# A change to a kernel

A Trainium2 kernel in raw Bass. Each change is traced through the code before it is run; then its result is given, and at the end why.

## The inputs

The reference program's inputs, by name, type and shape:

~~~text
x: float32 [16, 128, 128]
ctx_1024: float32 [16, 128, 128]
L0_xattn_igate_w: float32 [8, 384]
L0_xattn_igate_b: float32 [8]
L0_xattn_fgate_w: float32 [8, 384]
L0_xattn_fgate_b: float32 [8]
L0_xattn_ln_scale: float32 [128]
L0_ffn_k0: bool [256, 512]
L0_ffn_k1: bool [512, 512]
L0_ffn_k2: bool [512, 128]
L0_ffn_s0: float32 []
L0_ffn_s1: float32 []
L0_ffn_s2: float32 []
~~~

## The kernel

This version passes the check below.

~~~python
from contextlib import ExitStack
import concourse.bass as bass
from concourse import mybir
F32 = mybir.dt.float32
F16 = mybir.dt.float16
BF16 = mybir.dt.bfloat16
U8 = mybir.dt.uint8
ALU = mybir.AluOpType
ACT = mybir.ActivationFunctionType
B, S, D = 16, 128, 128
NH = 8
DH = D // NH
GB = 4
NG = B // GB
FG = 2
NF = B // FG
FFN_LAG = 5
SLOTS = B + FFN_LAG + 2
F = 512
FT = F // 128
FU = 2
ACT_HEADS = 2
FB = 3
LAST = 2 * FT // FU
VW = 32
ONE = DH
TOK = FG * S
XR = 3 * GB
LN_EPS = 1e-5
EPS = 1e-6
LOWEST = -3.0e38
DIRECT = GB
NEVER = 1e30
QK_SCALE = 1.0 / DH ** 0.5
X2_SCALE = 2.0 ** 12
W0_SCALE = 2.0 ** -4
W1_SCALE = 2.0 ** -9
OUT_SCALE = 8.0 / (X2_SCALE * W0_SCALE * W1_SCALE)
def ffn_of_slot(n):
    f, r = divmod(n - FFN_LAG, FG)
    early, late = (([(f - 1, 3)], [(f, 0), (f, 1)]), ([(f - 1, LAST)], [(f, 2)]))[r]
    return tuple([(i, m) for i, m in part if 0 <= i < NF] for part in (early, late))
SUMS = [at for n in range(SLOTS) for part in ffn_of_slot(n) for at in part]
HIDDEN_SUMS = [at for at in SUMS if at[1] < LAST]
def sums_to(f, m):
    return SUMS.index((f, m)) + 1
def hidden_to(f, m):
    return HIDDEN_SUMS.index((f, m)) + 1
def xattn_ffn(nc, x, ctx_in, igate_w, igate_b, fgate_w, fgate_b, ln_scale, k0, k1, k2, s0, s1, s2, running_max, out):
    with ExitStack() as stack:
        def sb(name, shape, dt=F32):
            return stack.enter_context(nc.sbuf_tensor(name, shape, dt))
        def ps(name, shape, dt=F32):
            return stack.enter_context(nc.psum_tensor(name, shape, dt))
        def sem(name):
            return stack.enter_context(nc.semaphore(name))
        ident = sb("ident", [128, 128])
        ident16 = sb("ident16", [128, 128], F16)
        gate_rows = sb("gate_rows", [2 * NH, 3 * D])
        wq = sb("wq", [128, 2, VW])
        wkv = sb("wkv", [128, 2, VW])
        bias_in = sb("bias_in", [NH, 2])
        gate_b = sb("gate_b", [128, 2])
        lns = sb("lns", [128, D])
        ident_b = sb("ident_b", [128, 128], BF16)
        above = sb("above", [128, S], BF16)
        minus_half = sb("minus_half", [128, 1])
        s_in = sb("s_in", [128, 3])
        s_work = sb("s_work", [128, 8])
        k0_in = sb("k0_in", [128, 2, F], U8)
        k1_in = sb("k1_in", [128, FT, F], U8)
        k2_in = sb("k2_in", [128, FT, D], U8)
        w0 = sb("w0", [128, F], F16)
        w1 = sb("w1", [128, FT, F], F16)
        w2 = sb("w2", [128, FT, D], F16)
        xs = sb("xs", [128, B, D])
        cs_in = sb("cs_in", [128, B, D])
        vals = sb("vals", [128, 2, GB, NH, VW])
        xn = sb("xn", [128, 2 * GB, D])
        st_q = sb("st_q", [128, GB, 6])
        mv_q = sb("mv_q", [128, GB, 2])
        ve_q = sb("ve_q", [128, GB])
        rs_q = sb("rs_q", [128, GB])
        qcT = sb("qcT", [128, 2, GB, 2, S])
        q_heads = sb("q_heads", [128, 2, GB, NH // 2, S])
        f_min = sb("f_min", [128, S])
        f_abs = sb("f_abs", [128, S])
        f_exp = sb("f_exp", [128, S])
        f_ln = sb("f_ln", [128, S])
        cumf = sb("cumf", [128, S])
        a_row = sb("a_row", [128, S])
        max_row = sb("max_row", [128, 2, S])
        m_row = sb("m_row", [128, S])
        aT = sb("aT", [128, 2, GB, VW])
        em = sb("em", [128, 2, GB, VW])
        maxb = sb("maxb", [128, 2, GB, NH, S])
        dmat = sb("dmat", [128, 2, NH, S])
        cmat = sb("cmat", [128, 2, NH, S])
        oT = sb("oT", [128, 2, 2, S])
        den = sb("den", [128, 2, NH])
        hatt = sb("hatt", [128, 2, D])
        st_h = sb("st_h", [128, 2, 6])
        mv_h = sb("mv_h", [128, 2, 2])
        ve_h = sb("ve_h", [128, 2])
        rs_h = sb("rs_h", [128, 2])
        hsc = sb("hsc", [128, 2, D])
        x1 = sb("x1", [128, XR, D])
        st_x = sb("st_x", [128, 2, 6])
        mv_x = sb("mv_x", [128, 2, 2])
        ve_x = sb("ve_x", [128, 2])
        rs_x = sb("rs_x", [128, 2])
        x2 = sb("x2", [128, 2, D])
        x2p = sb("x2p", [128, 2, 2, D], F16)
        x2T = sb("x2T", [128, 2, 2, TOK], F16)
        h1 = sb("h1", [128, FT, 2, TOK], F16)
        h2 = sb("h2", [128, FT, 2, TOK], F16)
        outb = sb("outb", [128, 2, FG, D])
        pG = ps("pG", [128, 4, S])
        pS = ps("pS", [128, NH, S])
        pO = ps("pO", [128, 4, S])
        pX = ps("pX", [128, 2 * TOK], F32)
        pF = [ps(f"pF{i}", [128, 2, TOK], F32) for i in range(FB)]
        ctx_loaded = [sem(f"ctx_loaded{g}") for g in range(NG)]
        x_loaded = [sem(f"x_loaded{g}") for g in range(NG)]
        gatew_loaded = sem("gatew_loaded")
        ffnw_loaded = sem("ffnw_loaded")
        ffns_loaded = sem("ffns_loaded")
        lns_loaded = sem("lns_loaded")
        ident_ready = sem("ident_ready")
        consts_ready = sem("consts_ready")
        q_heads_cleared = [sem(f"q_heads_cleared{p}") for p in range(2)]
        cleared = sem("cleared")
        gatew_turned = sem("gatew_turned")
        gatew_ready = sem("gatew_ready")
        ffns_ready = sem("ffns_ready")
        w02_ready = sem("w02_ready")
        w1_ready = sem("w1_ready")
        q_stats = sem("q_stats")
        q_rstd = sem("q_rstd")
        xn_ready = sem("xn_ready")
        vals_ready = sem("vals_ready")
        turned = sem("turned")
        turned_out = sem("turned_out")
        gates_ready = sem("gates_ready")
        f_min_ready = sem("f_min_ready")
        f_ln_ready = sem("f_ln_ready")
        max_ready = sem("max_ready")
        a_ready = sem("a_ready")
        m_ready = sem("m_ready")
        am_turned = sem("am_turned")
        aT_ready = sem("aT_ready")
        am_taken = sem("am_taken")
        am_ready = sem("am_ready")
        max_stored = sem("max_stored")
        masked = sem("masked")
        max_spread = [[sem(f"max_spread{p}{j}") for j in range(GB)] for p in range(2)]
        heads_spread = [sem(f"heads_spread{p}") for p in range(2)]
        scores_ready = sem("scores_ready")
        exp_ready = sem("exp_ready")
        direct_spread = sem("direct_spread")
        c_ready = sem("c_ready")
        pv_ready = sem("pv_ready")
        oT_ready = sem("oT_ready")
        o_turned = sem("o_turned")
        o_read = sem("o_read")
        h_stats = sem("h_stats")
        h_centre = sem("h_centre")
        h_rstd = sem("h_rstd")
        x_stats = sem("x_stats")
        x_rstd = sem("x_rstd")
        x1_ready = sem("x1_ready")
        x2_ready = sem("x2_ready")
        x2_high = sem("x2_high")
        x2_low = sem("x2_low")
        x2_turned = sem("x2_turned")
        x2T_ready = sem("x2T_ready")
        ffn_sums = sem("ffn_sums")
        ffn_high = sem("ffn_high")
        ffn_low = sem("ffn_low")
        out_ready = sem("out_ready")
        out_stored = [sem(f"out_stored{p}") for p in range(2)]
        dve_own = sem("dve_own")
        act_own = sem("act_own")
        pool_own = sem("pool_own")
        def group_rows(dram, g):
            return dram[GB * g:GB * (g + 1)].rearrange("b s d -> s b d")
        def ffn_place(f, m):
            return pF[SUMS.index((f, m)) % FB][:, :]
        def direct_place(n, half):
            bank = 2 * (n % 2) + half
            if bank == FB:
                return pX[:, :].rearrange("p (h s) -> p h s", s=S)
            return pF[bank][:, :].rearrange("p a (h s) -> p (a h) s", s=S)
        def turn_place(g, part):
            if g == 1:
                return pS[:, 0:4] if part == 1 else pS[:, 4:8]
            return pG[:, :]
        def am_place(g):
            return pO[:, 2:4] if g == 0 else pG[:, 2:4]
        x2_turn = pX[:, :].bitcast(F16).rearrange("p (w e t) -> p w e t", w=2, e=2)
        def hidden(f, m, part):
            tile = FU * m % FT
            return (h1 if m < LAST // 2 else h2)[:, tile:tile + FU, part]
        def spread_head(queue, g, h):
            queue.dma_start(q_heads[DH * h:DH * (h + 1), g % 2, :, h % 4],
                            qcT[DH * h:DH * (h + 1), g % 2, :, 0]).then_inc(heads_spread[g % 2], 16)
        def store(sp, f):
            sp.wait_ge(out_ready, f + 1)
            sp.dma_start(out[FG * f:FG * (f + 1)].rearrange("b s d -> s b d"),
                         outb[:, f % 2]).then_inc(out_stored[f % 2], 16)
        block = stack.enter_context(nc.Block())
        @block.sync
        def _(sp):
            def load_x(g):
                sp.dma_start(xs[:, GB * g:GB * (g + 1)], group_rows(x, g)).then_inc(x_loaded[g], 16)
            def load_ctx(g):
                sp.dma_start(cs_in[:, GB * g:GB * (g + 1)], group_rows(ctx_in, g)).then_inc(ctx_loaded[g], 16)
            load_x(0)
            for n, bias in enumerate((igate_b, fgate_b)):
                sp.dma_start(bias_in[:, n:n + 1], bias.rearrange("(h a) -> h a", a=1)).then_inc(gatew_loaded, 16)
            load_x(1)
            load_ctx(1)
            for k_dram, k_in in ((k0, k0_in), (k1, k1_in), (k2, k2_in)):
                sp.dma_start(k_in[:, :, :], k_dram.rearrange("(c p) n -> p c n", p=128)).then_inc(ffnw_loaded, 16)
            load_x(2)
            def spread_heads(g):
                sp.wait_ge(q_heads_cleared[g % 2], 1)
                if g >= 2:
                    sp.wait_ge(scores_ready, 2 * GB * (g - 1))
                sp.wait_ge(turned_out, 2 * (g + 1))
                for h in range(ACT_HEADS if g == 0 else 0, NH):
                    spread_head(sp, g, h)
            spread_heads(0)
            load_x(3)
            load_ctx(2)
            load_ctx(3)
            spread_heads(1)
            for g in range(1, NG):
                p = g % 2
                sp.wait_ge(max_ready, g + 1)
                sp.dma_start(running_max[g], max_row[:, p, :]).then_inc(max_stored, 16)
                sp.wait_ge(max_stored, 16 * g)
                if g >= 3:
                    sp.wait_ge(exp_ready, GB * (g - 1))
                for j in range(GB):
                    sp.dma_start(maxb[:, p, j], running_max[g:g + 1, 32 * j:32 * j + NH].broadcast_to(
                        [128, NH, S])).then_inc(max_spread[p][j], 16)
                if g + 1 < NG:
                    spread_heads(g + 1)
            for f in range(NF):
                store(sp, f)
            for p in range(2):
                sp.wait_ge(out_stored[p], 16 * (NF // 2))
        @block.tensor
        def _(pe):
            def turn(g, part):
                if part == 1:
                    pe.wait_ge(ctx_loaded[g], 16)
                    if g >= 2:
                        pe.wait_ge(am_taken, g)
                else:
                    pe.wait_ge(xn_ready, GB * (g + 1))
                    if g != 1:
                        pe.wait_ge(turned_out, 2 * g + 1)
                for n in range(GB * g, GB * (g + 1)):
                    last = pe.transpose(turn_place(g, part)[:, n % GB], cs_in[:, n] if part == 1 else xn[:, n % (2 * GB)], ident[:, :])
                last.then_inc(turned, 1)
            def gates(g):
                if g == 0:
                    pe.wait_ge(gatew_ready, 1)
                pe.wait_ge(turned_out, 2 * (g + 1))
                for n in range(2):
                    for part, w in enumerate((wq, wkv)):
                        for j in range(GB):
                            last = pe.matmul(pG[32 * j:32 * j + VW, n], w[:, n, :], qcT[:, g % 2, j, part],
                                             start=(part == 0), stop=(part == 1))
                last.then_inc(gates_ready, 1)
            def turn_a(g):
                pe.wait_ge(a_ready, g + 1)
                if g >= 1:
                    pe.wait_ge(am_taken, g)
                pe.transpose(am_place(g)[:, 0], a_row[:, :], ident[:, :]).then_inc(am_turned, 1)
            def turn_m(g):
                pe.wait_ge(m_ready, g + 1)
                if g == 0:
                    pe.wait_ge(aT_ready, 1)
                pe.transpose(am_place(g)[:, 1], m_row[:, :], ident[:, :]).then_inc(am_turned, 1)
            def bar(n):
                if n >= 2:
                    pe.wait_ge(exp_ready, n - 1)
                for half in range(2):
                    pe.matmul(direct_place(n, half), ident_b[:, :], above[:, :].unsqueeze(1).broadcast_to([128, 4, S]),
                              start=True, stop=False)
            def spread_max(batches, half):
                pe.wait_ge(max_ready, 1)
                for i in range(4):
                    h = 4 * half + i
                    for n in batches:
                        rows = slice(32 * n, 32 * (n + 1))
                        last = pe.matmul(direct_place(n, half)[:, i],
                                         ident[rows, 32 * n + h:32 * n + h + 1].broadcast_to([32, 128]),
                                         max_row[rows, 0], start=False, stop=(i == 3))
                last.then_inc(direct_spread, 1)
            def bar_and_spread(n):
                bar(n)
                for half in range(2):
                    spread_max((n,), half)
            def scores(n):
                g, j = divmod(n, GB)
                if n == 0:
                    pe.wait_ge(turned_out, 4)
                if j == 0:
                    pe.wait_ge(heads_spread[g % 2], 16 * NH * (g // 2 + 1))
                for half in range(2):
                    if n >= 1:
                        pe.wait_ge(c_ready, 2 * (n - 1) + half + 1)
                    rows = slice(64 * half, 64 * (half + 1))
                    pe.matmul(pS[:, 4 * half:4 * half + 4].rearrange("p h s -> p (h s)"), qcT[rows, g % 2, j, 1],
                              q_heads[rows, g % 2, j].rearrange("p h s -> p (h s)"),
                              start=True, stop=True).then_inc(scores_ready, 1)
            def weigh(n):
                pe.wait_ge(vals_ready, n + 1)
                if n == 0:
                    pe.wait_ge(am_taken, 1)
                else:
                    pe.wait_ge(o_read, n)
                for half in range(2):
                    pe.wait_ge(c_ready, 2 * n + half + 1)
                    for i in range(4):
                        h = 4 * half + i
                        last = pe.matmul(pO[32 * i:32 * i + VW, half], vals[:, n // GB % 2, n % GB, h],
                                         cmat[:, n % 2, h], start=True, stop=True)
                last.then_inc(pv_ready, 1)
            def turn_o(n):
                pe.wait_ge(oT_ready, n + 1)
                for half in range(2):
                    last = pe.transpose(pO[:, 2 + half], oT[:, n % 2, half], ident[:, :])
                last.then_inc(o_turned, 1)
            def turn_x2(n):
                f, j = divmod(n, FG)
                if j == 0 and f >= 2:
                    pe.wait_ge(x2T_ready, f - 1)
                pe.wait_ge(x2_high, n + 1)
                pe.wait_ge(x2_low, n + 1)
                for part in range(2):
                    last = pe.transpose(x2_turn[:, f % 2, part, S * j:S * (j + 1)], x2p[:, n % 2, part], ident16[:, :])
                last.then_inc(x2_turned, 1)
            def ffn(f, m):
                at = SUMS.index((f, m))
                if at >= FB:
                    f_before, m_before = SUMS[at - FB]
                    if m_before == LAST:
                        pe.wait_ge(out_ready, f_before + 1)
                    else:
                        pe.wait_ge(ffn_low, hidden_to(f_before, m_before))
                bank = ffn_place(f, m)
                if m == LAST:
                    for j in range(FG):
                        for k in range(FT):
                            if j == 0 and k % FU == 0:
                                pe.wait_ge(ffn_low, hidden_to(f, LAST // 2 + k // FU))
                            for part in range(2):
                                last = pe.matmul(bank[:, 0, D * j:D * (j + 1)], h2[:, k, part, S * j:S * (j + 1)],
                                                 w2[:, k], start=(k == 0 and part == 0),
                                                 stop=(k == FT - 1 and part == 1))
                    last.then_inc(ffn_sums, 1)
                    return
                for u in range(FU):
                    tile = (FU * m + u) % FT
                    columns = slice(128 * tile, 128 * (tile + 1))
                    if m < LAST // 2:
                        if m == 0:
                            pe.wait_ge(w02_ready, 2)
                            pe.wait_ge(x2T_ready, f + 1)
                        for part in range(2):
                            last = pe.matmul(bank[:, u], w0[:, columns], x2T[:, f % 2, part],
                                             start=(part == 0), stop=(part == 1))
                    else:
                        pe.wait_ge(w1_ready, 2)
                        for k in range(FT):
                            if u == 0 and k % FU == 0:
                                pe.wait_ge(ffn_low, hidden_to(f, k // FU))
                            for part in range(2):
                                last = pe.matmul(bank[:, u], w1[:, k, columns], h1[:, k, part],
                                                 start=(k == 0 and part == 0), stop=(k == FT - 1 and part == 1))
                last.then_inc(ffn_sums, 1)
            def keep_busy(products):
                for _ in range(products):
                    pe.matmul(pF[FB - 1][:, 0, 0:128], ident[:, :], ident[:, :], start=True, stop=True)
            pe.wait_ge(ident_ready, 1)
            keep_busy(8)
            pe.wait_ge(consts_ready, 1)
            pe.wait_ge(gatew_loaded, 16 * 4)
            for part in range(3):
                last = pe.transpose(pF[0][0:D, 0, 2 * NH * part:2 * NH * (part + 1)], gate_rows[:, D * part:D * (part + 1)],
                                    ident[0:2 * NH, 0:2 * NH])
            for j in range(GB):
                last = pe.matmul(pF[0][32 * j:32 * j + VW, 0, 6 * NH:6 * NH + 2], ident[0:NH, 0:VW], bias_in[:, :], start=True, stop=True)
            last.then_inc(gatew_turned, 1)
            turn(0, 1)
            keep_busy(8)
            turn(0, 0)
            keep_busy(2)
            gates(0)
            turn(1, 1)
            keep_busy(4)
            bar(0)
            bar(1)
            turn(1, 0)
            turn_a(0)
            spread_max((0, 1), 0)
            spread_max((0, 1), 1)
            turn_m(0)
            gates(1)
            scores(0)
            bar_and_spread(2)
            for n in range(SLOTS):
                g, k = divmod(n, GB)
                prepare = n < B and g + 1 < NG
                early, late = ffn_of_slot(n)
                if prepare and k == 0 and n > 0:
                    gates(g + 1)
                if 0 < n < B:
                    scores(n)
                if prepare and (k == 1 and g > 0):
                    turn_a(g + 1)
                    turn_m(g + 1)
                if k == 3 and g + 2 < NG:
                    turn(g + 2, 1)
                if 0 <= n - 1 < B:
                    weigh(n - 1)
                if n == 1:
                    turn_a(1)
                    turn_m(1)
                if 0 <= n - 4 < B:
                    turn_x2(n - 4)
                if k == 3 and g + 2 < NG:
                    turn(g + 2, 0)
                for f, m in early:
                    ffn(f, m)
                if 0 <= n - 1 < B:
                    turn_o(n - 1)
                if n == 1:
                    bar_and_spread(3)
                for f, m in late:
                    ffn(f, m)
        @block.scalar
        def _(act):
            own = [0]
            def step(ins):
                own[0] += 1
                ins.then_inc(act_own, 1)
                act.wait_ge(act_own, own[0])
            def turn_out(g, part):
                act.wait_ge(turned, 2 * g + 2 - part)
                if part == 1 and g >= 2:
                    act.wait_ge(scores_ready, 2 * GB * (g - 1))
                act.copy(qcT[:, g % 2, :, part], turn_place(g, part)).then_inc(turned_out, 1)
            def gate_logs(g):
                act.wait_ge(f_min_ready, g + 1)
                step(act.activation(f_abs[:, :], pG[:, 1], ACT.Abs, bias=gate_b[:, 1:2]))
                step(act.activation(f_exp[:, :], f_abs[:, :], ACT.Exp, scale=-1.0))
                act.activation(f_ln[:, :], f_exp[:, :], ACT.Ln, bias=1.0).then_inc(f_ln_ready, 1)
            def ffn_weights_1(part):
                act.wait_ge(ffns_ready, 1)
                act.wait_ge(ffnw_loaded, 16 * 3)
                rows = slice(2 * part, 2 * part + 2)
                act.activation(w1[:, rows, :], k1_in[:, rows, :], ACT.Identity, bias=s_work[:, 6:7],
                               scale=s_work[:, 5:6]).then_inc(w1_ready, 1)
            def em_row(g):
                return em[:, g % 2].rearrange("p j h -> p (j h)")
            def take_a(g):
                act.wait_ge(am_turned, 1 if g == 0 else 2 * g + 2)
                act.copy(aT[:, g % 2].rearrange("p j h -> p (j h)"), am_place(g)[:, 0]).then_inc(aT_ready, 1)
            def take_m(g):
                act.wait_ge(am_turned, 2 * g + 2)
                if g >= 2:
                    act.wait_ge(o_read, GB * (g - 1))
                act.activation(em_row(g), am_place(g)[:, 1], ACT.Exp, scale=-1.0).then_inc(am_taken, 1)
            def em_guard(g):
                act.wait_ge(am_taken, g + 1)
                act.activation(em_row(g), em_row(g), ACT.Copy, bias=EPS).then_inc(am_ready, 1)
            def decay(n, heads):
                if n >= B:
                    return
                g, j = divmod(n, GB)
                if n < DIRECT:
                    act.wait_ge(direct_spread, 2 * max(n - 1, 0) + heads[0] // 4 + 1)
                if heads[0] == 0:
                    act.wait_ge(aT_ready, g + 1)
                    if n >= DIRECT:
                        act.wait_ge(masked, n - DIRECT + 1)
                    if n >= 2:
                        act.wait_ge(c_ready, 2 * (n - 1))
                for h in heads:
                    source = direct_place(n, h // 4)[:, h % 4] if n < DIRECT else maxb[:, g % 2, j, h]
                    last = act.activation(dmat[:, n % 2, h], source, ACT.Exp,
                                          bias=aT[:, g % 2, j, h:h + 1], scale=-1.0)
                if heads[-1] == NH - 1:
                    last.then_inc(exp_ready, 1)
            def take_o(n):
                act.wait_ge(pv_ready, n + 1)
                if n >= 2:
                    act.wait_ge(o_turned, n - 1)
                act.copy(oT[:, n % 2], pO[:, 0:2]).then_inc(oT_ready, 1)
            def x2_take_high(n):
                act.wait_ge(x2_ready, n + 1)
                if n >= 2:
                    act.wait_ge(x2_turned, n - 1)
                act.copy(x2p[:, n % 2, 0], x2[:, n % 2]).then_inc(x2_high, 1)
            def high(f, m):
                if m == LAST:
                    return
                act.wait_ge(ffn_sums, sums_to(f, m))
                act.activation(hidden(f, m, 0), ffn_place(f, m), ACT.Relu).then_inc(ffn_high, 1)
            act.preload_act_table_set("natural_log_exp_and_others")
            act.dma_start(cs_in[:, 0:GB], group_rows(ctx_in, 0)).then_inc(ctx_loaded[0], 16)
            act.dma_start(gate_rows[0:NH, :], igate_w).then_inc(gatew_loaded, 16)
            act.dma_start(gate_rows[NH:2 * NH, :], fgate_w).then_inc(gatew_loaded, 16)
            act.dma_start(lns[:, :], ln_scale.rearrange("(a d) -> a d", a=1).broadcast_to([128, D])).then_inc(lns_loaded, 16)
            for i, s in enumerate((s0, s1, s2)):
                act.dma_start(s_in[:, i:i + 1], s.rearrange("(a d) -> a d", a=1).broadcast_to([128, 1])).then_inc(ffns_loaded, 16)
            act.wait_ge(consts_ready, 1)
            turn_out(0, 1)
            turn_out(0, 0)
            for h in range(ACT_HEADS):
                if h == 0:
                    act.wait_ge(q_heads_cleared[0], 1)
                    act.wait_ge(turned_out, 2)
                spread_head(act, 0, h)
            gate_logs(0)
            turn_out(1, 1)
            turn_out(1, 0)
            take_a(0)
            decay(0, range(NH // 2))
            decay(0, range(NH // 2, NH))
            take_m(0)
            em_guard(0)
            gate_logs(1)
            for n in range(SLOTS):
                g, k = divmod(n, GB)
                prepare = n < B and g + 1 < NG
                for f, m in ffn_of_slot(n - 1)[1]:
                    high(f, m)
                if prepare and k == 0 and n > 0:
                    gate_logs(g + 1)
                if prepare and k == 1 and g > 0:
                    take_a(g + 1)
                    take_m(g + 1)
                    em_guard(g + 1)
                if k == 3 and g + 2 < NG:
                    turn_out(g + 2, 1)
                if 0 <= n - 1 < B:
                    take_o(n - 1)
                if k == 3 and g + 2 < NG:
                    turn_out(g + 2, 0)
                if n == 2:
                    take_a(1)
                    take_m(1)
                    em_guard(1)
                for half in range(2):
                    decay(n + 1, range(4 * half, 4 * half + 4))
                for f, m in ffn_of_slot(n)[0]:
                    high(f, m)
                if 0 <= n - 3 < B:
                    x2_take_high(n - 3)
                if n in (1, 2):
                    ffn_weights_1(n - 1)
        @block.vector
        def _(dve):
            own = [0]
            def mark(ins):
                own[0] += 1
                ins.then_inc(dve_own, 1)
                return own[0]
            def step(ins):
                dve.wait_ge(dve_own, mark(ins))
            def q_statistics(n):
                if n >= B:
                    return None
                if n % GB == 0:
                    dve.wait_ge(x_loaded[n // GB], 16)
                return mark(dve.bn_stats(st_q[:, n % GB], xs[:, n]))
            def q_moments(n, stats):
                if n >= B:
                    return
                dve.wait_ge(dve_own, stats)
                if n >= GB:
                    dve.wait_ge(q_rstd, n - GB + 1)
                dve.bn_aggr(mv_q[:, n % GB], st_q[:, n % GB]).then_inc(q_stats, 1)
            def norm_q(n):
                if n >= B:
                    return
                dve.wait_ge(q_rstd, n + 1)
                dve.wait_ge(q_stats, n + 1)
                if n >= 2 * GB and n % GB == 0:
                    dve.wait_ge(turned, 2 * (n // GB - 1))
                dve.tensor_scalar(xn[:, n % (2 * GB)], xs[:, n], mv_q[:, n % GB, 0:1], rs_q[:, n % GB:n % GB + 1],
                                  ALU.subtract, ALU.mult).then_inc(xn_ready, 1)
            def forget_min(g):
                dve.wait_ge(gates_ready, g + 1)
                dve.tensor_scalar(f_min[:, :], pG[:, 1], gate_b[:, 1:2], 0.0, ALU.add, ALU.min).then_inc(f_min_ready, 1)
            def gate_scans(g):
                dve.wait_ge(f_ln_ready, g + 1)
                dve.wait_ge(f_min_ready, g + 1)
                step(dve.tensor_tensor_scan(cumf[:, :], f_min[:, :], f_ln[:, :], 0.0, ALU.add, ALU.subtract))
                if g >= 1:
                    dve.wait_ge(am_turned, 2 * g)
                dve.scalar_tensor_tensor(out=a_row[:, :], in0=pG[:, 0], scalar=gate_b[:, 0:1], in1=cumf[:, :],
                                         op0=ALU.add, op1=ALU.subtract).then_inc(a_ready, 1)
                dve.wait_ge(a_ready, g + 1)
                if g == 2:
                    dve.wait_ge(direct_spread, 6)
                if g >= 3:
                    dve.wait_ge(max_stored, 16 * (g - 2))
                dve.tensor_tensor_scan(max_row[:, g % 2], a_row[:, :], a_row[:, :], LOWEST,
                                       ALU.max, ALU.max).then_inc(max_ready, 1)
                dve.wait_ge(max_ready, g + 1)
                dve.tensor_tensor(m_row[:, :], cumf[:, :], max_row[:, g % 2], ALU.add).then_inc(m_ready, 1)
            def make_c(n):
                dve.wait_ge(exp_ready, n + 1)
                if n >= 2:
                    dve.wait_ge(pv_ready, n - 1)
                for half in range(2):
                    part = slice(4 * half, 4 * half + 4)
                    dve.wait_ge(scores_ready, 2 * n + half + 1)
                    dve.scalar_tensor_tensor(out=cmat[:, n % 2, part].rearrange("p h s -> p (h s)"),
                                             in0=pS[:, part].rearrange("p h s -> p (h s)"), scalar=QK_SCALE,
                                             in1=dmat[:, n % 2, part].rearrange("p h s -> p (h s)"),
                                             op0=ALU.mult, op1=ALU.mult).then_inc(c_ready, 1)
            def by_head(n):
                return pO[:, 2:4].rearrange("p a (i v) -> p (a i) v", v=VW)
            def normalizer_1(n):
                dve.wait_ge(o_turned, n + 1)
                dve.wait_ge(am_ready, n // GB + 1)
                return mark(dve.scalar_tensor_tensor(out=den[:, n % 2], in0=by_head(n)[:, :, ONE], scalar=EPS,
                                                     in1=em[:, n // GB % 2, n % GB, 0:NH],
                                                     op0=ALU.subtract, op1=ALU.max, reverse0=True))
            def normalizer_2(n, before):
                dve.wait_ge(dve_own, before)
                return mark(dve.scalar_tensor_tensor(out=den[:, n % 2], in0=by_head(n)[:, :, ONE], scalar=EPS,
                                                     in1=den[:, n % 2], op0=ALU.add, op1=ALU.max))
            def normalizer_3(n, before):
                dve.wait_ge(dve_own, before)
                return mark(dve.reciprocal(den[:, n % 2], den[:, n % 2]))
            def head_out(n, before):
                dve.wait_ge(dve_own, before)
                dve.tensor_tensor(hatt[:, n % 2].rearrange("p (h d) -> p h d", d=DH), by_head(n)[:, :, 0:DH],
                                  den[:, n % 2].unsqueeze(2).broadcast_to([128, NH, DH]), ALU.mult).then_inc(o_read, 1)
            def h_statistics(n):
                dve.wait_ge(o_read, n + 1)
                return mark(dve.bn_stats(st_h[:, n % 2], hatt[:, n % 2]))
            def h_moments(n, before):
                dve.wait_ge(dve_own, before)
                dve.bn_aggr(mv_h[:, n % 2], st_h[:, n % 2]).then_inc(h_stats, 1)
            def h_centred(n):
                if n == 0:
                    dve.wait_ge(lns_loaded, 16)
                dve.wait_ge(h_stats, n + 1)
                dve.scalar_tensor_tensor(out=hsc[:, n % 2], in0=hatt[:, n % 2], scalar=mv_h[:, n % 2, 0:1],
                                         in1=lns[:, :], op0=ALU.subtract, op1=ALU.mult).then_inc(h_centre, 1)
            def residual(n):
                if not 0 <= n < B:
                    return
                if n >= XR and n % FG == 0:
                    dve.wait_ge(out_ready, (n - XR) // FG + 1)
                dve.wait_ge(h_centre, n + 1)
                dve.wait_ge(h_rstd, n + 1)
                dve.scalar_tensor_tensor(out=x1[:, n % XR], in0=hsc[:, n % 2], scalar=rs_h[:, n % 2:n % 2 + 1],
                                         in1=xs[:, n], op0=ALU.mult, op1=ALU.add).then_inc(x1_ready, 1)
            def x_statistics(n):
                dve.wait_ge(x1_ready, n + 1)
                return mark(dve.bn_stats(st_x[:, n % 2], x1[:, n % XR]))
            def x_moments(n, before):
                dve.wait_ge(dve_own, before)
                dve.bn_aggr(mv_x[:, n % 2], st_x[:, n % 2]).then_inc(x_stats, 1)
            def norm_x(n):
                if not 0 <= n < B:
                    return
                e = n % 2
                dve.wait_ge(x_rstd, n + 1)
                dve.wait_ge(x_stats, n + 1)
                if n >= 2:
                    dve.wait_ge(x2_low, n - 1)
                dve.tensor_scalar(x2[:, e], x1[:, n % XR], mv_x[:, e, 0:1], rs_x[:, e:e + 1],
                                  ALU.subtract, ALU.mult).then_inc(x2_ready, 1)
            def take_x2T(f):
                dve.wait_ge(x2_turned, FG * (f + 1))
                if f >= 2:
                    dve.wait_ge(ffn_sums, sums_to(f - 2, LAST // 2 - 1))
                dve.tensor_copy(x2T[:, f % 2], x2_turn[:, f % 2]).then_inc(x2T_ready, 1)
            def low(f, m):
                if m == LAST:
                    dve.wait_ge(ffn_sums, sums_to(f, m))
                    if f >= 2:
                        dve.wait_ge(out_stored[f % 2], 16 * (f // 2))
                    dve.scalar_tensor_tensor(out=outb[:, f % 2].rearrange("p j d -> p (j d)"), in0=ffn_place(f, m)[:, 0],
                                             scalar=s_work[:, 7:8],
                                             in1=x1[:, FG * f % XR:FG * f % XR + FG].rearrange("p j d -> p (j d)"),
                                             op0=ALU.mult, op1=ALU.add).then_inc(out_ready, 1)
                    return
                dve.wait_ge(ffn_high, hidden_to(f, m))
                dve.scalar_tensor_tensor(out=hidden(f, m, 1), in0=ffn_place(f, m), scalar=0.0, in1=hidden(f, m, 0),
                                         op0=ALU.max, op1=ALU.subtract).then_inc(ffn_low, 1)
            def ffn_weights_0_2():
                dve.wait_ge(ffnw_loaded, 16 * 3)
                step(dve.tensor_tensor(w0[:, :], k0_in[:, 0], k0_in[:, 1], ALU.subtract))
                dve.wait_ge(ffns_ready, 1)
                dve.tensor_scalar(w0[:, :], w0[:, :], s_work[:, 4:5], None, ALU.mult).then_inc(w02_ready, 1)
                dve.tensor_scalar(w2[:, :, :], k2_in[:, :, :], 2.0, 1.0, ALU.mult, ALU.subtract).then_inc(w02_ready, 1)
            def gate_cols(part):
                return pF[0][0:D, 0, 2 * NH * part:2 * NH * (part + 1)].rearrange("p (n h) -> p n h", n=2)
            dve.memset(q_heads[:, 0], 0.0).then_inc(q_heads_cleared[0], 1)
            step(dve.memset(wq[:, :, :], 0.0))
            dve.memset(wkv[:, :, :], 0.0).then_inc(cleared, 1)
            dve.wait_ge(cleared, 1)
            def q_group(g):
                at = q_statistics(GB * g)
                for n in range(GB * g, GB * (g + 1)):
                    after = q_statistics(n + 1) if n + 1 < GB * (g + 1) else None
                    q_moments(n, at)
                    at = after
            def norm_group(g):
                for n in range(GB * g, GB * (g + 1)):
                    norm_q(n)
            q_group(0)
            norm_group(0)
            dve.wait_ge(gatew_turned, 1)
            step(dve.tensor_copy(gate_b[:, :], pF[0][:, 0, 6 * NH:6 * NH + 2]))
            step(dve.tensor_copy(wq[:, :, 0:NH], gate_cols(0)))
            step(dve.tensor_copy(wkv[:, :, 0:NH], gate_cols(1)))
            dve.tensor_tensor(wkv[:, :, 0:NH], gate_cols(2), wkv[:, :, 0:NH], ALU.add).then_inc(gatew_ready, 1)
            q_group(1)
            forget_min(0)
            norm_group(1)
            gate_scans(0)
            q_group(2)
            ffn_weights_0_2()
            forget_min(1)
            for n in range(SLOTS):
                g, k = divmod(n, GB)
                prepare = n < B and g + 1 < NG
                before = ffn_of_slot(n - 1)[1]
                early, late = ffn_of_slot(n)
                behind = 0 <= n - 1 < B
                for f, m in before:
                    low(f, m)
                if prepare and k == 0 and n > 0:
                    forget_min(g + 1)
                if n < B:
                    make_c(n)
                if n == 0:
                    gate_scans(1)
                    norm_group(2)
                if prepare and k == 0 and n > 0:
                    gate_scans(g + 1)
                if (n - FFN_LAG) % FG == 0 and 0 <= n - FFN_LAG < B:
                    take_x2T((n - FFN_LAG) // FG)
                q_at = q_statistics(n + 3 * GB)
                if behind:
                    at = normalizer_1(n - 1)
                if n >= 1:
                    norm_q(n + 3 * GB - 1)
                if behind:
                    at = normalizer_2(n - 1, at)
                residual(n - 2)
                if behind:
                    at = normalizer_3(n - 1, at)
                norm_x(n - 3)
                if behind:
                    head_out(n - 1, at)
                if 0 <= n - 2 < B:
                    x_at = x_statistics(n - 2)
                if behind:
                    at = h_statistics(n - 1)
                q_moments(n + 3 * GB, q_at)
                if 0 <= n - 2 < B:
                    x_moments(n - 2, x_at)
                if behind:
                    h_moments(n - 1, at)
                for f, m in early:
                    low(f, m)
                if behind:
                    h_centred(n - 1)
        @block.gpsimd
        def _(pool):
            own = [0]
            def step(ins):
                own[0] += 1
                ins.then_inc(pool_own, 1)
                pool.wait_ge(pool_own, own[0])
            def rstd(dst, var, work, scale):
                step(pool.tensor_scalar(work, var, LN_EPS, scale, ALU.add, ALU.mult))
                return pool.tensor_tensor(dst, work, minus_half[:, :], ALU.pow)
            def q_scale(n, count=1):
                if n >= B:
                    return
                e = n % GB
                pool.wait_ge(q_stats, n + count)
                if n >= GB:
                    pool.wait_ge(xn_ready, n + count - GB)
                step(pool.tensor_scalar(ve_q[:, e:e + count], mv_q[:, e:e + count, 1], LN_EPS, None, ALU.add))
                pool.tensor_tensor(rs_q[:, e:e + count], ve_q[:, e:e + count],
                                   minus_half[:, :].broadcast_to([128, count]), ALU.pow).then_inc(q_rstd, count)
            def take_values(n):
                if n >= B:
                    return
                g, j = divmod(n, GB)
                if j == 0:
                    pool.wait_ge(ctx_loaded[g], 16)
                if n >= 2 * GB:
                    pool.wait_ge(pv_ready, n - 2 * GB + 1)
                pool.tensor_copy(vals[:, g % 2, j, :, 0:DH], cs_in[:, n].rearrange("p (h d) -> p h d", d=DH)).then_inc(vals_ready, 1)
            def mask(n):
                if not DIRECT <= n < B:
                    return
                g, j = divmod(n, GB)
                pool.wait_ge(max_spread[g % 2][j], 16 * ((g + 1) // 2))
                pool.affine_select(out=maxb[:, g % 2, j], in_=maxb[:, g % 2, j], compare_op=ALU.is_ge, fill=NEVER,
                                   base=0, pattern=[[0, NH], [1, S]], channel_multiplier=-1).then_inc(masked, 1)
            def h_scale(n):
                e = n % 2
                pool.wait_ge(h_stats, n + 1)
                if n >= 2:
                    pool.wait_ge(x1_ready, n - 1)
                rstd(rs_h[:, e:e + 1], mv_h[:, e, 1:2], ve_h[:, e:e + 1], 1.0).then_inc(h_rstd, 1)
            def x_scale(n):
                e = n % 2
                pool.wait_ge(x_stats, n + 1)
                if n >= 2:
                    pool.wait_ge(x2_ready, n - 1)
                rstd(rs_x[:, e:e + 1], mv_x[:, e, 1:2], ve_x[:, e:e + 1], X2_SCALE ** -2).then_inc(x_rstd, 1)
            def x2_take_low(n):
                pool.wait_ge(x2_high, n + 1)
                pool.tensor_tensor(x2p[:, n % 2, 1], x2[:, n % 2], x2p[:, n % 2, 0], ALU.subtract).then_inc(x2_low, 1)
            def ffn_scalars():
                pool.wait_ge(ffns_loaded, 16 * 3)
                step(pool.tensor_scalar(s_work[:, 0:2], s_in[:, 0:2], 0.0, 2.0, ALU.is_ge, ALU.mult))
                step(pool.tensor_scalar(s_work[:, 0:2], s_work[:, 0:2], 1.0, None, ALU.subtract))
                step(pool.tensor_tensor(s_work[:, 2:4], s_work[:, 0:2], s_in[:, 0:2], ALU.mult))
                step(pool.tensor_scalar(s_work[:, 4:5], s_work[:, 0:1], W0_SCALE, None, ALU.mult))
                step(pool.tensor_scalar(s_work[:, 5:6], s_work[:, 1:2], 2.0 * W1_SCALE, None, ALU.mult))
                step(pool.tensor_scalar(s_work[:, 6:7], s_work[:, 1:2], -W1_SCALE, None, ALU.mult))
                step(pool.tensor_tensor(s_work[:, 7:8], s_work[:, 2:3], s_work[:, 3:4], ALU.mult))
                step(pool.tensor_tensor(s_work[:, 7:8], s_work[:, 7:8], s_in[:, 2:3], ALU.mult))
                pool.tensor_scalar(s_work[:, 7:8], s_work[:, 7:8], OUT_SCALE, None, ALU.mult).then_inc(ffns_ready, 1)
            step(pool.memset(minus_half[:, :], -0.5))
            step(pool.memset(ident[:, :], 0.0))
            pool.affine_select(out=ident[:, :], in_=ident[:, :], compare_op=ALU.not_equal, fill=1.0, base=0,
                               pattern=[[-1, 128]], channel_multiplier=1).then_inc(ident_ready, 1)
            pool.wait_ge(ident_ready, 1)
            step(pool.tensor_copy(ident16[:, :], ident[:, :]))
            step(pool.tensor_copy(ident_b[:, :], ident[:, :]))
            step(pool.memset(above[:, :], NEVER))
            step(pool.affine_select(out=above[:, :], in_=above[:, :], compare_op=ALU.is_gt, fill=0.0,
                                    base=0, pattern=[[-1, S]], channel_multiplier=1))
            step(pool.memset(vals[:, :, :, :, DH:VW], 0.0))
            pool.memset(vals[:, :, :, :, ONE:ONE + 1], 1.0).then_inc(consts_ready, 1)
            pool.wait_ge(consts_ready, 1)
            pool.memset(q_heads[:, 1], 0.0).then_inc(q_heads_cleared[1], 1)
            q_scale(0, GB)
            q_scale(GB, GB)
            ffn_scalars()
            take_values(0)
            take_values(1)
            q_scale(2 * GB, GB)
            for n in range(SLOTS):
                mask(n + 2)
                if n < 2:
                    take_values(n + 2)
                take_values(n + GB)
                if 0 <= n - 3 < B:
                    x2_take_low(n - 3)
                q_scale(n + 3 * GB)
                if 0 <= n - 2 < B:
                    x_scale(n - 2)
                if 0 <= n - 1 < B:
                    h_scale(n - 1)
_INS = ['x', 'ctx_1024', 'L0_xattn_igate_w', 'L0_xattn_igate_b', 'L0_xattn_fgate_w', 'L0_xattn_fgate_b',
        'L0_xattn_ln_scale', 'L0_ffn_k0', 'L0_ffn_k1', 'L0_ffn_k2', 'L0_ffn_s0', 'L0_ffn_s1', 'L0_ffn_s2']
def kernel(**inputs):
    import numpy as np
    import concourse.bacc as bacc
    from concourse.bass_utils import run_bass_kernel_spmd
    nc = bacc.Bacc("TRN2", target_bir_lowering=False, num_devices=1)
    arrays, args = {}, []
    for name in _INS:
        a = np.ascontiguousarray(inputs[name])
        arrays[f"in_{name}"] = a
        args.append(nc.dram_tensor(f"in_{name}", a.shape, mybir.dt.from_np(a.dtype), kind="ExternalInput").ap())
    running_max = nc.dram_tensor("running_max", [NG, 128, S], F32, kind="Internal").ap()
    out = nc.dram_tensor("out", [B, S, D], F32, kind="ExternalOutput").ap()
    xattn_ffn(nc, *args, running_max, out)
    result = run_bass_kernel_spmd(nc, [arrays], core_ids=[0])
    return result.results[0]["out"]
~~~

## The check

Each version is built for the chip and then run in the instruction-level simulator with its race detector on. The run must end, and the outputs must be finite and agree with the reference within bounds. A version can fail by a data race, a semaphore race, a deadlock, NaN or inf, wrong values, a read of memory that it has not written, or a refusal by the build. The simulator fills memory that was never written with NaN and refuses most reads of bytes that still belong to an earlier tile. The race detector takes semaphore waits and drains, with what follows from them, as order. Queue order serves between TensorE's matmuls and transposes, except in the row-tile case below; on another engine it does not order a compute instruction's write after an earlier compute instruction's read, whatever the distance. It also counts as data races, when nothing orders them, two engines on one PSUM bank and 32-partition quadrant, reads included; two matmuls from different row tiles of one tiling mode into one bank and quadrant; and two Pool instructions in which different Q7 cores both read or both write the same 16 partitions, the cores being counted from each operand's start partition. A wait on an engine's compute instruction covers its earlier compute instructions. Most reads of SBUF or PSUM bytes last written under another tensor's name are refused, padding included.

## Change 1, to the kernel above

~~~diff
--- before.py
+++ after.py
@@ -36,7 +36,16 @@
 W0_SCALE = 2.0 ** -4
 W1_SCALE = 2.0 ** -9
 OUT_SCALE = 8.0 / (X2_SCALE * W0_SCALE * W1_SCALE)
+LAST_PAIRS = {B + 1: ([(NF - 3, 3)], [(NF - 2, 0), (NF - 2, 1)]),
+              B + 2: ([(NF - 3, LAST)], [(NF - 2, 2), (NF - 1, 0), (NF - 1, 1)]),
+              B + 3: ([(NF - 2, 3)], [(NF - 1, 2)]),
+              B + 4: ([(NF - 2, LAST)], [(NF - 1, 3)]),
+              B + 5: ([(NF - 1, LAST)], [])}
 def ffn_of_slot(n):
+    if n in LAST_PAIRS:
+        return LAST_PAIRS[n]
+    if n >= B + FFN_LAG + 1:
+        return [], []
     f, r = divmod(n - FFN_LAG, FG)
     early, late = (([(f - 1, 3)], [(f, 0), (f, 1)]), ([(f - 1, LAST)], [(f, 2)]))[r]
     return tuple([(i, m) for i, m in part if 0 <= i < NF] for part in (early, late))
@@ -432,7 +441,7 @@
                 if n == 1:
                     turn_a(1)
                     turn_m(1)
-                if 0 <= n - 4 < B:
+                if 0 <= n - 4 < B - 1:
                     turn_x2(n - 4)
                 if k == 3 and g + 2 < NG:
                     turn(g + 2, 0)
@@ -443,6 +452,8 @@
                 if n == 1:
                     bar_and_spread(3)
                 for f, m in late:
+                    if (f, m) == (NF - 1, 0):
+                        turn_x2(B - 1)
                     ffn(f, m)
         @block.scalar
         def _(act):
@@ -754,7 +765,7 @@
                     norm_group(2)
                 if prepare and k == 0 and n > 0:
                     gate_scans(g + 1)
-                if (n - FFN_LAG) % FG == 0 and 0 <= n - FFN_LAG < B:
+                if (n - FFN_LAG) % FG == 0 and 0 <= n - FFN_LAG < B - FG:
                     take_x2T((n - FFN_LAG) // FG)
                 q_at = q_statistics(n + 3 * GB)
                 if behind:
@@ -782,6 +793,8 @@
                     low(f, m)
                 if behind:
                     h_centred(n - 1)
+                if n == B + 2:
+                    take_x2T(NF - 1)
         @block.gpsimd
         def _(pool):
             own = [0]
~~~

### Trace

1. Hunks in order.
   - Hunk 1 adds `LAST_PAIRS` for slots 17 to 21 and an empty return for n >= 22. It alters `SUMS`, `HIDDEN_SUMS`, the pF bank rotation, and every threshold on `ffn_sums`, `ffn_high`, `ffn_low`.
   - Hunk 2 limits the regular `turn_x2(n - 4)` to batches 0..14.
   - Hunk 3 issues `turn_x2(15)` on TensorE just before `ffn(7, 0)` (pX, x2p, `x2_turned`).
   - Hunk 4 limits the regular `take_x2T` to f = 0..6.
   - Hunk 5 adds `take_x2T(7)` at the end of DVE slot 18 (pX, x2T, `x2T_ready`).

2. Is any sum lost or doubled? NF = 8, LAST = 4.
   - The old formula gives slot 17: (5,3) | (6,0),(6,1); 18: (5,4) | (6,2); 19: (6,3) | (7,0),(7,1); 20: (6,4) | (7,2); 21: (7,3); 22: (7,4).
   - The new table gives 17 unchanged; 18: (5,4) | (6,2),(7,0),(7,1); 19: (6,3) | (7,2); 20: (6,4) | (7,3); 21: (7,4); 22 empty.
   - There are 40 entries, each once. From index 28 on: (5,3)28, (6,0)29, (6,1)30, (5,4)31, (6,2)32, (7,0)33, (7,1)34, (6,3)35, (7,2)36, (6,4)37, (7,3)38, (7,4)39.

3. Do ACT and DVE follow that order? ACT runs `high` for the late part of n-1 and then the early part of n. DVE runs `low` the same way. Both sequences equal `SUMS`, so `hidden_to` and `sums_to` name the right increments. In slot 22 both handle late of 21, which is empty, and (7,4) is handled by the early part of slot 21.

4. pF rotation, FB = 3. (7,0) at 33 takes bank 0 and waits for `low` of index 30, (6,1). (7,1) at 34 waits for `out_ready` 6 from index 31, (5,4). (6,3) at 35 waits for `low` of (6,2). (7,2) waits for (7,0), (6,4) for (7,1), (7,3) for (6,3), and (7,4) for (7,2). `f_before, m_before = SUMS[at - FB]` covers every reuse.

5. Can the moved transpose and copy hang?
   - In slot 18 DVE does `norm_x(15)`, giving `x2_ready` 16. ACT does `x2_take_high(15)` and Pool does `x2_take_low(15)` in the same slot.
   - TensorE finishes `ffn(6,2)`, which needs lows (6,0) and (6,1) from the start of DVE slot 18. It then waits for `x2_high` 16 and `x2_low` 16, and raises `x2_turned` to 16.
   - DVE meanwhile passes `low(5,4)`, whose sum was issued earlier on TensorE, and reaches `take_x2T(7)`, which waits for `x2_turned` 16 and `sums_to(5,1)`.
   - `ffn(7,0)` then gets `x2T_ready` 8, and `ffn(7,1)` needs `out_ready` 6, already posted by `low(5,4)`. No cycle exists.

6. pX bank and x2T. `take_x2T(6)` still runs in slot 17 before `norm_x(14)` in DVE order, and `turn_x2(14)` waits for `x2_high` 15, which follows `x2_ready` 15, so that read is over before TensorE writes pX again. `take_x2T(7)` waits for all 16 transposes, and nothing writes pX afterwards. x2T slot 1 was last read by (5,1), which `sums_to(5, 1)` covers. These moves are ordered.

7. Which hidden buffers do the moved sums touch? `hidden` returns `(h1 if m < LAST // 2 else h2)[:, tile:tile + FU, part]`. h1 is declared `[128, FT, 2, TOK]`, so there is no double buffer over f. `high(7,0)` writes h1[:, 0:2, 0] and `low(7,0)` writes h1[:, 0:2, 1]. The same bytes held f = 6. Who still reads f = 6 there? Both `ffn(6,2)` and `ffn(6,3)` do, through `w1[:, k, columns], h1[:, k, part]` with k = 0..3. In the old order (6,3) came before (7,0), so the wait on the sum of (7,0) covered the reads. Now (6,3) is index 35, after 33 and 34.

8. Is the ACT write held behind `ffn(6,3)` by anything else? `high(7,0)` waits `act.wait_ge(ffn_sums, sums_to(f, m))` = 34. TensorE reaches 34 on finishing (7,0), two sums before (6,3), whose completion makes 36. ACT work in slots 18 and 19 before it is `take_o`, `x2_take_high(15)` and `high(6,2)`, none of which waits on sum 36. The write is not ordered after the read.

9. Is it ordered the other way? `ffn(6,3)` waits for `ffn_low` at `hidden_to(6,2)` (bank reuse), for `w1_ready`, and for `hidden_to(6,0)` and `hidden_to(6,1)`. All stand before `hidden_to(7,0)`. The preceding `ffn(7,1)` waits for `out_ready` 6, which precedes `high(7,0)` as well. So the TensorE read of h1 and the ACT write of h1 are concurrent. `high(7,1)` waits for 35, also below 36, and races on tiles 2,3. `low(7,0)` and `low(7,1)` race on the low halves.

10. Does h2 suffer the same? `high(7,2)` waits for sum 37 and writes h2[:, 0:2]. `ffn(6,4)`, index 37, whose completion is count 38, reads h2 of f = 6. Its waits reach `hidden_to(7,1)` for the bank and `hidden_to(6,3)` for data, neither of which covers (7,2). This is a second unordered pair. (7,3) at 38 follows (6,4) at 37, so `high(7,3)` at count 39 is safe.

11. Remaining places. x1 rows for f = 6, 7 are not reused, since XR = 12 and no batch follows 15. `outb` waits on `out_stored` in unchanged f order. The semaphores keep a single incrementing engine each. New operands do not appear, so legality is unaffected.

12. Weighing. The semaphore chains close and the run should end. The single-buffered h1 is overwritten by f = 7 while the second half of the w1 product for f = 6 is still to read it, with no wait either way on any schedule. The h2 pair follows the same pattern one slot later. Wrong values for batches 12 and 13 are a likely companion, but the unordered access is certain and is met first. The forecast is a data race between TensorE's read of h1 in `ffn(6,3)` and ScalarE's write in `high(7,0)`.

Verdict before the run: it fails with a data race (chance of passing: 3 in 100).

### Result

The version failed with a data race.

~~~text
RaceCondition: Single-core race (core 0)
READ(h1) without proper synchronization with prior op WRITE(h1) which is Activation instruction #231, but this READ is only synchronized with Activation instructions through #230.
Prior Instruction I-1748 : ACT Activation wait:S[ffn_sums]>=34 out=[dt.float16@h1_set:[[2048, 128], [512, 2], [1, 256]]] in=[dt.float32@pF0_set:[[512, 128], [1, 512]], 0, 1, 0] func=ActivationFunctionType.Relu  update:S[ffn_high]++1
Current Instruction I-1236 :  PE Matmult wait:S[ffn_low]>=25 out=[dt.float32@pF2_set:[[512, 128], [1, 256]]] in=[dt.float16@h1_set:[[2048, 128], [1, 256]], dt.float16@w1_set+256:[[2048, 128], [1, 128]]] start_tensor_calc=True stop_tensor_calc=False tile_size=(128, 128) tile_position=(0, 0) 
~~~

## Trying a fix

Steps 7 to 9 found this: ACT `high(7, 0)` passes at `ffn_sums` 34 and writes `h1`, while the PE Matmult is in `ffn(6, 3)`, waiting for `ffn_low` 25, `hidden_to(6, 0)`. Step 10's `h2` pair needs the same missing wait on the previous readers.

~~~diff
--- before.py
+++ after.py
@@ -524,4 +524,6 @@
                     return
                 act.wait_ge(ffn_sums, sums_to(f, m))
+                if f >= 1:
+                    act.wait_ge(ffn_sums, sums_to(f - 1, 3 if m < LAST // 2 else LAST))
                 act.activation(hidden(f, m, 0), ffn_place(f, m), ACT.Relu).then_inc(ffn_high, 1)
             act.preload_act_table_set("natural_log_exp_and_others")
~~~

`high(7, 0)` and `high(7, 1)` now wait for sum 36, `high(7, 2)` for 38; `low` follows through `ffn_high`. The risk is a deadlock. But `ffn(6, 3)` needs lows only through (6, 2), and `ffn(6, 4)` needs lows through (6, 3), all handled before the new waits block. `ffn(7, 2)`, between them, needs the lows of (7, 0) and (7, 1), which sum 36 releases. For earlier f the waits are already met. A hidden second fault is the remaining doubt. Chance of passing: 93 in 100.

The patched version passed the check.

The pass confirms both waits together, but the run did not test the `h2` wait alone, and the patched version was not run on a chip. The patch cures the fault and keeps the new order. It gives up letting `high(7, 0)` and `high(7, 1)` run beside `ffn(6, 3)`. The forecast's "all handled before the new waits block" is false for (6, 3): its high and low follow the waits for 36. Only the waits for 38 come later.

## Why change 1 failed

The rule comes from the message and the code: ScalarE may overwrite a hidden buffer that has no second copy over f only after the last TensorE product that reads the old contents.

Before the change the order of `SUMS` gave this without a wait of its own. (6,3) had index 33 and (7,0) index 34, so the wait of `high(7,0)` for its own sum, count 35, also covered the reads of (6,3). In the same way (6,4) preceded (7,2).

A chip is exposed too: the Trainium skill (Trainium Architecture) has the engines run in parallel, ordered only through semaphores. Whether it gives wrong values there is not run.

The trace in hindsight. The forecast was right. Steps 7 to 9 decided it, naming the very pair in the message.

Step 1 is too wide in "every threshold on `ffn_sums`, `ffn_high`, `ffn_low`". `SUMS` keeps its first 33 entries, so the thresholds of the sums through (6,2) stay the same, as do those of (7,3) and (7,4). Step 2 lists the order rightly.

Step 8 is false in "ACT work in slots 18 and 19 before it is `take_o`, `x2_take_high(15)` and `high(6,2)`". The last `take_o` is `take_o(15)`, in slot 16. The work there is `high(6,0)`, `high(6,1)`, `x2_take_high(15)` and `high(6,2)`, none waiting for sum 36, so the conclusion stands.

Step 11 is too wide in "The semaphores keep a single incrementing engine each". `gatew_loaded` and `heads_spread[0]` are raised by DMAs issued from both the sync and the scalar queues, before and after the change. The semaphores whose thresholds the change moves do have one incrementing engine each, so the forecast does not depend on it.

The failing run settles the `h1` pair. The `h2` pair of step 10, `high(7,2)` at 37 against `ffn(6,4)` at 38, recounts correctly, but no run showed it: the first run stopped at `h1`, and the patched version orders both pairs. The pass also bears out step 5, that the moved transpose and copy do not hang. The message gives no values, so the wrong batches 12 and 13 stay unshown.

To carry over. When a producer of the next group is moved ahead of a consumer of the current one, check every intermediate buffer without a copy per group: the write must be ordered after the last reader of the old contents, for example by a wait that reaches the count this reader raises, through a chain of other waits, or by an explicit drain between two instructions of one engine. Covering the rotating PSUM banks does not cover these buffers.
